# A change to a kernel

A Trainium2 kernel in Tile for eight cores. Each change is traced through the code before it is run; then its result is given, and at the end why.

## The inputs

From the reference program:

~~~python
kernel_name = 'mk_xattn_ffn_d1_seqx_r2_09bacb'
~~~

The reference program's inputs, by name, type and shape, before any split over the cores:

~~~text
x: bfloat16 [2, 2048, 512]
ctx_1024: bfloat16 [2, 128, 512]
L0_xattn_Wq: bfloat16 [512, 512]
L0_xattn_bq: bfloat16 [512]
L0_xattn_Wk: bfloat16 [512, 512]
L0_xattn_bk: bfloat16 [512]
L0_xattn_Wv: bfloat16 [512, 512]
L0_xattn_bv: bfloat16 [512]
L0_xattn_Wo: bfloat16 [512, 512]
L0_xattn_bo: bfloat16 [512]
L0_ffn_router_w: bfloat16 [16, 512]
L0_ffn_correction_bias: bfloat16 [16]
L0_ffn_gate_w: bfloat16 [16, 512, 128]
L0_ffn_up_w: bfloat16 [16, 512, 128]
L0_ffn_down_w: bfloat16 [16, 128, 512]
L0_ffn_shared_gate_w: bfloat16 [1024, 512]
L0_ffn_shared_up_w: bfloat16 [1024, 512]
L0_ffn_shared_down_w: bfloat16 [512, 1024]
~~~

## The kernel

This version passes the check below.

~~~python
import numpy as np
import ml_dtypes
import concourse.bass as bass
from concourse import mybir
from concourse.libnrt import PhysicalAddress
from concourse.replica_groups import get_dma_mask_from_physical, logical_to_physical_core_id
F32 = mybir.dt.float32
BF = mybir.dt.bfloat16
ALU = mybir.AluOpType
ACTF = mybir.ActivationFunctionType
AX = mybir.AxisListType
L = 2048
SCALE = 0.25 / 512.0
EPS = 1e-5
def input_shard_spec():
    return {
        "x": ("core_a", ("core_b", "hbm"), None),
        "ctx_1024": ("core_a", None, None),
    }
def _constants():
    n = np.arange(L)
    h = np.zeros(L)
    odd = n % 2 == 1
    h[odd] = (2.0 / L) / np.tan(np.pi * n[odd] / L)
    q = np.arange(128)
    idx = (128 * np.arange(16)[None, :, None] + q[None, None, :] - q[:, None, None]) % L
    t = -h[idx].astype(np.float32)
    hi = t.astype(ml_dtypes.bfloat16)
    lo = (t - hi.astype(np.float32)).astype(ml_dtypes.bfloat16)
    hilb = np.stack([hi, lo], 1).reshape(128, 2 * 2048)
    sel = np.zeros((2, 80, 3, 48))
    for r in range(8):
        b, qq = divmod(r, 4)
        for m in range(2):
            for c in range(5):
                g = (4 * qq - 1 + m + c) % 16
                for v, i in enumerate((g, 15 - g, (16 - g) % 16)):
                    sel[b, 10 * r + 5 * m + c, v, i] += 1
                    sel[b, 10 * r + 5 * m + c, v, [16 + i, 32 + i]] += 1 - 2 * m
    sel = sel.reshape(2 * 80, 144).astype(np.float32)
    pick = np.zeros((4, 16, 5))
    for qq in range(4):
        for a in range(5):
            pick[qq, (4 * qq - 1 + a) % 16, a] = 1
    pick = pick.reshape(64, 5).astype(ml_dtypes.bfloat16)
    return hilb, sel, pick
def kernel(tc, ins, outs):
    nc = tc.nc
    out = outs[0]
    groups = [list(range(8))]
    hilb_np, sel_np, pick_np = _constants()
    hilb_d = nc.inline_tensor(hilb_np, name="c_hilb")
    sel_d = nc.inline_tensor(sel_np, name="c_sel")
    pick_d = nc.inline_tensor(pick_np, name="c_pick")
    gsk = nc.dram_tensor("gsk", [128 * 770], F32)
    combd = nc.dram_tensor("combd", [16, 512], BF)
    pid_sp = nc.sync.partition_id()
    V, A, P, G, SP = nc.vector, nc.scalar, nc.tensor, nc.gpsimd, nc.sync
    from contextlib import ExitStack
    with ExitStack() as es:
        es.enter_context(tc.manual_schedule())
        wp = es.enter_context(tc.sbuf_pool(name="wp", bufs=1))
        ps = es.enter_context(tc.psum_pool(name="ps", bufs=1))
        natcm = tc.sbuf_pool(name="nat", bufs=1)
        nat = natcm.__enter__()
        EARLY = {"sg_n", "su_n", "sd_n", "hilb", "sk", "wk_t", "wq_t", "wv_t", "wqT", "gsb", "wo_t", "x_t", "xT",
                 "rsb", "nmb", "ahi", "alo", "khi", "klo", "k32", "ctxT", "ctx_t", "prodb", "prod", "lnb", "vocT2", "bo_b", "xcT", "s32", "v32", "vT"}
        def T(shape, dt, name, **kw):
            return (nat if name in EARLY else wp).tile(shape, dt, name=name, **kw)
        def PS(name, dt=F32, cols=512, tag="t"):
            return ps.tile([128, cols], dt, name=name, tag=tag, bufs=4)
        anti = T([128, 128], BF, "anti")
        ident = T([128, 128], BF, "ident")
        ident32 = T([128, 128], F32, "ident32")
        onehot = T([128, 10, 10], F32, "onehot")
        blk = T([16, 16, 16], F32, "blk")
        inv512b = T([128, 128], BF, "inv512b")
        ones32 = T([128, 16], F32, "ones32")
        inv512 = T([128, 1], F32, "inv512")
        epsc = T([128, 1], F32, "epsc")
        warm = T([128, 512], BF, "warm", tag="wv")
        V.memset(warm[:], 0.0)
        V.memset(epsc[:], EPS)
        V.memset(inv512b[:], 1.0 / 512)
        V.memset(inv512[:], 1.0 / 512)
        V.memset(ones32[:], 1.0)
        def pat(t, pattern, base, mult):
            G.memset(t, 0.0)
            G.affine_select(out=t, in_=t, compare_op=ALU.not_equal, fill=1.0, base=base, pattern=pattern,
                            channel_multiplier=mult)
        pat(anti[:], [[1, 128]], -127, 1)
        pat(ident[:], [[-1, 128]], 0, 1)
        pat(ident32[:], [[-1, 128]], 0, 1)
        pat(blk[:], [[-1, 16], [0, 16]], 0, 1)
        G.memset(onehot[:], 0.0)
        for c in range(10):
            G.memset(onehot[:, c, c:c + 1], 1.0)
        gsb = T([128, 768], F32, "gsb")
        G.memset(gsb[:, 0:128], 0.0)
        G.memset(gsb[:, 640:768], 0.0)
        dT = T([10, 256], F32, "dT")
        G.memset(dT[:, 128:129], 0.0)
        A.preload_act_table_set("natural_log_exp_and_others")
        ctx_t = T([128, 512], BF, "ctx_t")
        SP.dma_start(out=ctx_t[:], in_=ins["ctx_1024"][0])
        wk_t = T([128, 4, 512], BF, "wk_t", tag="re")
        SP.dma_start(out=wk_t[:], in_=ins["L0_xattn_Wk"][:, :].rearrange("(p k) n -> p k n", p=128))
        wq_t = T([128, 4, 512], BF, "wq_t")
        SP.dma_start(out=wq_t[:], in_=ins["L0_xattn_Wq"][:, :].rearrange("(p k) n -> p k n", p=128))
        bkv = T([128, 2, 4], BF, "bkv")
        A.dma_start(out=bkv[:, 0, :], in_=ins["L0_xattn_bk"][:].rearrange("(p j) -> p j", j=4))
        x_t = T([128, 4, 512], BF, "x_t")
        SP.dma_start(out=x_t[:], in_=ins["x"][0].rearrange("(i p) c -> p i c", p=128))
        A.dma_start(out=bkv[:, 1, :], in_=ins["L0_xattn_bv"][:].rearrange("(p j) -> p j", j=4))
        bo_c = T([128, 4], BF, "bo_c")
        A.dma_start(out=bo_c[:], in_=ins["L0_xattn_bo"][:].rearrange("(p k) -> p k", k=4))
        rw_n = T([16, 512], BF, "rw_n")
        A.dma_start(out=rw_n[:], in_=ins["L0_ffn_router_w"][:, :])
        wv_t = T([128, 4, 512], BF, "wv_t")
        SP.dma_start(out=wv_t[:], in_=ins["L0_xattn_Wv"][:, :].rearrange("(p k) n -> p k n", p=128))
        bo_b = T([128, 512], BF, "bo_b")
        SP.dma_start(out=bo_b[:], in_=ins["L0_xattn_bo"][:].partition_broadcast(128))
        wo_t = T([128, 4, 512], BF, "wo_t")
        SP.dma_start(out=wo_t[:], in_=ins["L0_xattn_Wo"][:, :].rearrange("(p k) n -> p k n", p=128))
        hilb = T([128, 2, 16, 128], BF, "hilb")
        sg_n = T([128, 8, 512], BF, "sg_n")
        sg_v = ins["L0_ffn_shared_gate_w"][:, :].rearrange("(j q) c -> q j c", q=128)
        SP.dma_start(out=sg_n[:], in_=sg_v)
        sel = T([80, 3, 48], F32, "sel")
        SP.dma_start(out=sel[:].rearrange("r v c -> r (v c)"), in_=sel_d[bass.ds(pid_sp // 4 * 80, 80), :])
        pick = T([16, 5], BF, "pick")
        SP.dma_start(out=pick[:], in_=pick_d[bass.ds(pid_sp % 4 * 16, 16), :])
        cb_b = T([128, 16], BF, "cb_b")
        SP.dma_start(out=cb_b[:], in_=ins["L0_ffn_correction_bias"][:].partition_broadcast(128))
        su_n = T([128, 8, 512], BF, "su_n")
        sd_n = T([128, 4, 1024], BF, "sd_n")
        su_v = ins["L0_ffn_shared_up_w"][:, :].rearrange("(j q) c -> q j c", q=128)
        hilb_v = hilb_d[:, :].rearrange("p (h d r) -> p h d r", h=2, d=16)
        SP.dma_start(out=hilb[:, 0], in_=hilb_v[:, 0])
        def rsqrt(dst, var, name, n, scale=1.0):
            ln = T([128, n], F32, name, **({"tag": "rc"} if n == 512 else {}))
            A.activation(ln[:], var, ACTF.Ln, bias=epsc[:], scale=scale)
            A.activation(dst, ln[:], ACTF.Exp, scale=-0.5)
        def cols4(w, k, j):
            return w[:, k, :].rearrange("p (q j) -> p j q", j=4)[:, j, :]
        def csplit(w, k):
            return w.rearrange("t (p k) -> t k p", k=4)[:, k, :]
        sgT = T([128, 8, 4, 128], BF, "sgT")
        suT = T([128, 8, 4, 128], BF, "suT")
        sdT = T([128, 8, 512], BF, "sdT")
        def shared_batch(n, ev, tag="acc"):
            w, h = divmod(n, 4)
            pp = PS(f"p_s{n}", BF, 1024, tag=tag)
            for jj in range(2):
                for k in range(4):
                    o = 128 * (4 * jj + k)
                    j = 2 * h + jj
                    src = sd_n[:, k, 128 * j:128 * j + 128] if w == 2 else csplit((sg_n, su_n)[w][:, j, :], k)
                    P.transpose(pp[:, o:o + 128], src, ident[:])
            def evacuate(ev):
                if w == 2:
                    ev(sdT[:, 2 * h:2 * h + 2, :], pp[:].rearrange("p (j c) -> p j c", j=2))
                else:
                    ev((sgT, suT)[w][:, 2 * h:2 * h + 2], pp[:].rearrange("p (j k c) -> p j k c", j=2, k=4))
            if ev is None:
                return evacuate
            evacuate(ev)
        pwarm = PS("p_warm", tag="acc")
        for i in range(5):
            P.matmul(pwarm[:], warm[:, 0:128], warm[:], start=True, stop=True)
        p1 = PS("p_ctx", BF, 1024)
        for k in range(4):
            P.transpose(p1[:, 128 * k:128 * k + 128], csplit(ctx_t[:], k), anti[:])
        ctxT = T([128, 4, 128], BF, "ctxT")
        V.tensor_copy(ctxT[:], p1[:, 0:512].rearrange("p (k s) -> p k s", k=4))
        for i in range(4):
            P.matmul(pwarm[:, 0:256], warm[:, 0:128], warm[:, 0:256], start=True, stop=True)
        bkv32 = T([128, 2, 4], F32, "bkv32")
        V.tensor_copy(bkv32[:, 0], bkv[:, 0])
        pk = PS("p_k")
        for j in range(4):
            for k in range(4):
                P.matmul(pk[:, 128 * j:128 * j + 128], cols4(wk_t, k, j), ctxT[:, k, :], start=k == 0, stop=k == 3)
        k32 = T([128, 4, 128], F32, "k32", tag="ra")
        V.tensor_tensor(k32[:], pk[:].rearrange("p (j s) -> p j s", j=4),
                        bkv32[:, 0, :].unsqueeze(2).to_broadcast([128, 4, 128]), ALU.add)
        khi = T([128, 4, 128], BF, "khi")
        A.copy(khi[:], k32[:])
        klo = T([128, 4, 128], BF, "klo")
        V.tensor_tensor(klo[:], k32[:], khi[:], ALU.subtract)
        wqT = T([128, 4, 4, 128], BF, "wqT")
        for h in range(2):
            pw = PS(f"p_wq{h}", BF, 1024)
            for jj in range(2):
                for k in range(4):
                    o = 128 * (4 * jj + k)
                    P.transpose(pw[:, o:o + 128], cols4(wq_t, k, 2 * h + jj), ident[:])
            (A.copy, V.tensor_copy)[h](wqT[:, 2 * h:2 * h + 2], pw[:].rearrange("p (j k c) -> p j k c", j=2, k=4))
        xT = T([128, 4, 512], BF, "xT")
        st1 = T([128, 4, 6], F32, "st1")
        mv1 = T([128, 4, 2], F32, "mv1")
        for i in range(2):
            V.bn_stats(st1[:, i, :], x_t[:, i, :])
        for h in range(2):
            px = PS(f"p_x{h}", BF, 1024, tag="acc")
            for kk in range(2):
                for i in range(4):
                    o = 512 * kk + 128 * i
                    P.transpose(px[:, o:o + 128], csplit(x_t[:, i, :], 2 * h + kk), ident[:])
            A.copy(xT[:, 2 * h:2 * h + 2, :], px[:].rearrange("p (k t) -> p k t", k=2))
        for i in range(2, 4):
            V.bn_stats(st1[:, i, :], x_t[:, i, :])
        for i in range(4):
            V.bn_aggr(mv1[:, i, :], st1[:, i, :])
        nmean = T([128, 4], BF, "nmean")
        V.tensor_scalar(nmean[:], mv1[:, :, 0], -1.0, None, ALU.mult)
        rs1 = T([128, 4], F32, "rs1")
        pa = PS("p_a")
        for k in range(4):
            for j in range(4):
                P.matmul(pa[:, 128 * k:128 * k + 128], wqT[:, j, k, :], khi[:, j, :], start=j == 0, stop=False)
                P.matmul(pa[:, 128 * k:128 * k + 128], wqT[:, j, k, :], klo[:, j, :], start=False, stop=j == 3)
        rwc = T([16, 512], F32, "rwc", tag="rd")
        rsum = T([16, 2], F32, "rsum")
        A.activation(rwc[:], rw_n[:], ACTF.Identity, accum_out=rsum[:, 0:1])
        A.mul(rsum[:, 1:2], rsum[:, 0:1], -1.0 / 512)
        ahi = T([128, 4, 128], BF, "ahi")
        pav = pa[:].rearrange("p (k s) -> p k s", k=4)
        A.copy(ahi[:], pav)
        rsqrt(rs1[:], mv1[:, :, 1], "rs1l", 4)
        alo = T([128, 4, 128], BF, "alo")
        V.tensor_tensor(alo[:], pav, ahi[:], ALU.subtract)
        rs1h = T([128, 2, 4], BF, "rs1h")
        V.tensor_copy(rs1h[:, 0], rs1[:])
        V.tensor_tensor(rs1h[:, 1], rs1[:], rs1h[:, 0], ALU.subtract)
        asum32 = T([128, 128], F32, "asum32")
        V.tensor_reduce(asum32[:], pa[:].rearrange("p (k s) -> p s k", k=4), AX.X, ALU.add)
        asum = T([128, 128], BF, "asum")
        V.tensor_copy(asum[:], asum32[:])
        pv = PS("p_v", tag="acc")
        def values(j0, j1):
            for j in range(j0, j1):
                for k in range(4):
                    P.matmul(pv[:, 128 * j:128 * j + 128], cols4(wv_t, k, j), ctxT[:, k, :], start=k == 0, stop=k == 3)
        values(0, 2)
        A.activation(rwc[:], rw_n[:], ACTF.Identity, bias=rsum[:, 1:2])
        pgs = [PS(f"p_g{v}") for v in range(2)]
        halves = [slice(256 * v, 256 * v + 256) for v in range(2)]
        for v in range(2):
            for k in range(4):
                P.matmul(pgs[v][:, 0:256], ahi[:, k, :], xT[:, k, halves[v]], start=k == 0, stop=False)
        pmb = PS("p_mb", tag="acc")
        for i in range(4):
            P.matmul(pmb[:, 128 * i:128 * i + 128], nmean[:, i:i + 1].to_broadcast([128, 128]), ident[:], start=True, stop=True)
        nmb = T([128, 512], BF, "nmb")
        A.copy(nmb[:], pmb[:])
        prs = PS("p_rs", tag="acc")
        for i in range(4):
            for h in range(2):
                P.matmul(prs[:, 128 * i:128 * i + 128], rs1h[:, h, i:i + 1].to_broadcast([128, 128]), ident[:], start=h == 0, stop=h == 1)
        rsb = T([128, 512], F32, "rsb", tag="rc")
        A.copy(rsb[:], prs[:])
        gdst = gsk[0:128 * 768].rearrange("(s f) -> s f", f=768)
        for v in range(2):
            for k in range(4):
                P.matmul(pgs[v][:, 0:256], alo[:, k, :], xT[:, k, halves[v]], start=False, stop=False)
            P.matmul(pgs[v][:, 0:256], asum[:], nmb[:, halves[v]], start=False, stop=True)
            V.tensor_tensor(gsb[:, 128 + 256 * v:384 + 256 * v], pgs[v][:, 0:256], rsb[:, halves[v]], ALU.mult)
            SP.dma_start(out=gdst[:, 384 * v:384 * v + 384], in_=gsb[:, 384 * v:384 * v + 384])
        SP.dma_start(out=hilb[:, 1], in_=hilb_v[:, 1])
        sk = T([128, 2, 640], F32, "sk")
        SP.dma_start(out=sk[:, 0, :], in_=bass.AP(gsk, 127, [[767, 128], [1, 640]]))
        SP.dma_start(out=sk[:, 1, :], in_=bass.AP(gsk, 1, [[769, 128], [1, 640]]))
        xb = T([128, 4, 512], F32, "xb")
        for i in range(4):
            G.tensor_tensor(xb[:, i, :], x_t[:, i, :], bo_b[:], ALU.add)
        xcT = T([128, 4, 512], BF, "xcT", tag="re")
        for k in range(4):
            G.tensor_tensor(xcT[:, k, :], xT[:, k, :], nmb[:], ALU.add)
        SP.dma_start(out=su_n[:, 0:4], in_=su_v[:, 0:4])
        SP.dma_start(out=su_n[:, 4:8], in_=su_v[:, 4:8])
        ga, ua, da = [], [], []
        def load_experts(q, upto):
            es_ = slice(4 * q, 4 * q + 4)
            if len(ga) <= q:
                ga.append(T([128, 4, 4, 128], BF, f"ga{q}"))
                SP.dma_start(out=ga[q][:], in_=ins["L0_ffn_gate_w"][es_].rearrange("e (p k) h -> p e k h", p=128))
                ua.append(T([128, 4, 4, 128], BF, f"ua{q}"))
                SP.dma_start(out=ua[q][:], in_=ins["L0_ffn_up_w"][es_].rearrange("e (p k) h -> p e k h", p=128))
            if upto == 3:
                da.append(T([128, 4, 512], BF, f"da{q}"))
                SP.dma_start(out=da[q][:], in_=ins["L0_ffn_down_w"][es_].rearrange("e h c -> h e c"))
        V.tensor_copy(bkv32[:, 1], bkv[:, 1])
        values(2, 4)
        rwh = T([16, 2, 512], BF, "rwh")
        A.copy(rwh[:, 0], rwc[:])
        for n in range(3):
            shared_batch(n, A.copy)
        v32 = T([128, 4, 128], F32, "v32", tag="rb")
        V.tensor_tensor(v32[:], pv[:].rearrange("p (j s) -> p j s", j=4),
                        bkv32[:, 1, :].unsqueeze(2).to_broadcast([128, 4, 128]), ALU.add)
        vT = T([128, 2, 4, 128], BF, "vT")
        V.tensor_copy(vT[:, 0], v32[:])
        V.tensor_tensor(vT[:, 1], v32[:], vT[:, 0], ALU.subtract)
        V.tensor_tensor(rwh[:, 1], rwc[:], rwh[:, 0], ALU.subtract)
        pvo = PS("p_vo", tag="acc")
        for h in range(2):
            for j in range(4):
                P.matmul(pvo[:], vT[:, h, j, :], wo_t[:, j, :], start=h == 0 and j == 0, stop=h == 1 and j == 3)
        prw = PS("p_rw", BF, 1024, tag="acc")
        for h in range(2):
            for k in range(4):
                P.transpose(prw[:, 64 * h + 16 * k:64 * h + 16 * k + 16], csplit(rwh[:, h, :], k), ident[0:16, 0:16])
        rwT = T([128, 2, 4, 16], BF, "rwT")
        A.copy(rwT[:].rearrange("p h k e -> p (h k e)"), prw[:, 0:128])
        st2 = T([128, 4, 6], F32, "st2")
        mv2 = T([128, 4, 2], F32, "mv2")
        def xb_stats(i0, i1):
            for i in range(i0, i1):
                V.bn_stats(st2[:, i, :], xb[:, i, :])
        xb_stats(0, 2)
        vst = T([128, 6], F32, "vst")
        vmv = T([128, 2], F32, "vmv")
        V.bn_stats(vst[:], pvo[:])
        V.bn_aggr(vmv[:], vst[:])
        voc = T([128, 512], BF, "voc")
        vocl = T([128, 512], BF, "vocl")
        V.tensor_scalar(voc[:], pvo[:], vmv[:, 0:1], None, ALU.subtract)
        V.scalar_tensor_tensor(vocl[:], pvo[:], vmv[:, 0:1], voc[:], ALU.subtract, ALU.subtract)
        shared_batch(3, A.copy)
        vo = T([128, 512], BF, "vo", tag="wv")
        A.copy(vo[:], pvo[:])
        xb_stats(2, 4)
        for i in range(4):
            V.bn_aggr(mv2[:, i, :], st2[:, i, :])
        plog = PS("p_log")
        plv = plog[:, 0:64].rearrange("p (i e) -> p i e", i=4)
        for h in range(2):
            for k in range(4):
                P.matmul(plv, bo_c[:, k:k + 1].to_broadcast([128, 128]),
                         rwT[:, h, k, :].unsqueeze(1).to_broadcast([128, 4, 16]), start=h == 0 and k == 0, stop=False)
        for i in range(4):
            for h in range(2):
                for k in range(4):
                    P.matmul(plog[:, 16 * i:16 * i + 16], xT[:, k, 128 * i:128 * i + 128], rwT[:, h, k, :], start=False, stop=False)
        pd = PS("p_d")
        for c in range(10):
            o = 128 * (c % 5)
            P.matmul(pd[0:10, 0:128], onehot[:, c, :], sk[:, c // 5, o:o + 128], start=c == 0, stop=c == 9)
        V.tensor_copy(dT[:, 0:128], pd[0:10, 0:128])
        V.tensor_copy(dT[:, 129:256], pd[0:10, 127:0:-1])
        pvt = PS("p_vt", BF, 1024, tag="acc")
        for h in range(2):
            for k in range(4):
                P.transpose(pvt[:, 512 * h + 128 * k:512 * h + 128 * k + 128], csplit((voc, vocl)[h][:], k), ident[:])
        vocT2 = T([128, 2, 4, 128], BF, "vocT2")
        A.mul(vocT2[:, 0].rearrange("p k s -> p (k s)"), pvt[:, 0:512], 2.0)
        V.tensor_scalar(vocT2[:, 1].rearrange("p k s -> p (k s)"), pvt[:, 512:1024], 2.0, None, ALU.mult)
        shared_batch(4, A.copy)
        shared_batch(5, A.copy)
        hl = [(h, g, k) for (h, g) in ((0, 0), (0, 1), (1, 0)) for k in range(4)]
        def value_products():
            pq = PS("p_q", tag="acc")
            pgq = PS("p_gq")
            for n, (h, g, k) in enumerate(hl):
                P.matmul(pq[:, 0:128], vocT2[:, h, k, :], vocT2[:, g, k, :], start=n == 0, stop=n == 11)
            for h in range(2):
                for k in range(4):
                    P.matmul(pq[:, 128:129], vocT2[:, h, k, :], bo_c[:, k:k + 1], start=h == 0 and k == 0, stop=h == 1 and k == 3)
            for n, (h, g, k) in enumerate(hl):
                P.matmul(pq[:, 144:160], vocT2[:, h, k, :], rwT[:, g, k, :], start=n == 0, stop=n == 11)
            for k in range(4):
                P.matmul(pgq[:], vocT2[:, 0, k, :], xT[:, k, :], start=k == 0, stop=False)
            return pq, pgq
        def value_tail(pq):
            qh = T([128, 2, 128], BF, "qh")
            V.tensor_scalar(qh[:, 0], pq[:, 0:128], 0.25, None, ALU.mult)
            V.scalar_tensor_tensor(qh[:, 1], pq[:, 0:128], 0.25, qh[:, 0], ALU.mult, ALU.subtract)
            vbo2 = T([128, 1], F32, "vbo2")
            V.tensor_copy(vbo2[:], pq[:, 128:129])
            vorw = T([128, 2, 16], BF, "vorw")
            V.tensor_scalar(vorw[:, 0], pq[:, 144:160], 0.5, None, ALU.mult)
            V.scalar_tensor_tensor(vorw[:, 1], pq[:, 144:160], 0.5, vorw[:, 0], ALU.mult, ALU.subtract)
            return qh, vbo2, vorw
        dall = T([80, 256], F32, "dall")
        with tc.collective(replica_groups=groups, shared_outs=[dall[:]], sems=1) as cc:
            (recv,) = cc.sems
            inc = cc.remote_dma_broadcast_einops(dall[:], dT[:], remote_sem=recv, repeat="R p c -> S (R p) c")
            cc.wait_inc(recv, inc, acquire=[dall[:]])
        bst = T([128, 6], F32, "bst")
        bmv = T([128, 2], F32, "bmv")
        V.bn_stats(bst[:], bo_b[:])
        V.bn_aggr(bmv[:], bst[:])
        mv2h = T([128, 2, 4], BF, "mv2h")
        V.tensor_copy(mv2h[:, 0], mv2[:, :, 1])
        V.tensor_tensor(mv2h[:, 1], mv2[:, :, 1], mv2h[:, 0], ALU.subtract)
        boc = T([128, 4], F32, "boc")
        V.tensor_scalar(boc[:], bo_c[:], bmv[:, 0:1], None, ALU.subtract)
        gate = T([1, 4], F32, "gate")
        SP.dma_start(out=gate[:], in_=dall[0:1, 0:4])
        SP.dma_start(out=sd_n[:], in_=ins["L0_ffn_shared_down_w"][:, :].rearrange("(m p) h -> p m h", p=128))
        load_experts(0, 2)
        def keep_warm(n):
            pw_ = PS("p_keep", tag="acc")
            for _ in range(n):
                P.matmul(pw_[:], ident[:], xcT[:, 0, :], start=True, stop=True)
        zf = T([128, 2, 32], BF, "zf")
        pz, py = PS("p_z"), PS("p_y")
        for (t, o, c0, c1) in ((pz, 0, 16, 48), (py, 32, 0, 16)):
            for n, (v, lo, wd) in enumerate(((0, 0, 128), (2, 0, 1), (1, 128, 128))):
                P.matmul(t[0:wd, o:o + c1 - c0], dall[:, lo:lo + wd], sel[:, v, c0:c1], start=n == 0, stop=n == 2 and t is pz)
        V.tensor_copy(zf[:, 0], pz[:, 0:32])
        V.tensor_tensor(zf[:, 1], pz[:, 0:32], zf[:, 0], ALU.subtract)
        keep_warm(1)
        for d in range(16):
            P.matmul(py[:, 32:48], hilb[:, 1, d, :], zf[:, 0, 16 - d:32 - d], start=False, stop=False)
        for d in range(16):
            P.matmul(py[:, 0:32].rearrange("p (h i) -> p h i", h=2), hilb[:, 0, d, :], zf[:, :, 16 - d:32 - d], start=False, stop=d == 15)
        keep_warm(1)
        corr = T([128, 16], F32, "corr")
        V.tensor_reduce(corr[:], py[:, 0:48].rearrange("p (h i) -> p i h", h=3), AX.X, ALU.add)
        pc = PS("p_c")
        pyv = pc[0:16, 0:128]
        P.transpose(pyv, corr[:], ident32[:])
        cT = T([16, 128], F32, "cT")
        NEG = -3.0e38
        cand = T([16, 16], F32, "cand")
        tmp1 = T([16, 128], F32, "tmp1")
        V.max(cand[:, 0:8], pyv)
        V.match_replace(tmp1[:], cand[:, 0:8], pyv, NEG)
        V.max(cand[:, 8:16], tmp1[:])
        cb = T([16, 16, 16], F32, "cb")
        V.tensor_tensor(cb[:], cand[:].unsqueeze(1).to_broadcast([16, 16, 16]), blk[:], ALU.mult)
        shared_batch(6, A.copy)
        A.copy(cT[:], pyv)
        shared_batch(7, V.tensor_copy)
        keep_warm(1)
        pt = PS("p_t")
        P.matmul(pt[0:16, 0:256], ones32[0:16, 0:16], cb[:].rearrange("p a b -> p (a b)"), start=True, stop=True)
        v16 = T([16, 16], F32, "v16")
        tmp2 = T([16, 256], F32, "tmp2")
        nmx = T([16, 1], F32, "nmx")
        e15 = T([16, 15], F32, "e15")
        den = T([16, 1], F32, "den")
        eall = T([16, 128], F32, "eall")
        rden = T([16, 1], F32, "rden")
        wsel = T([16, 128], F32, "wsel")
        wbf = T([16, 2, 128], BF, "wbf")
        pq, pgq = value_products()
        V.max(v16[:, 0:8], pt[0:16, 0:256])
        V.match_replace(tmp2[:], v16[:, 0:8], pt[0:16, 0:256], NEG)
        V.tensor_scalar(nmx[:], v16[:, 0:1], -SCALE, None, ALU.mult)
        V.max(v16[:, 8:16], tmp2[:])
        A.activation(eall[:], cT[:], ACTF.Exp, bias=nmx[:], scale=SCALE)
        A.activation(e15[:], v16[:, 0:15], ACTF.Exp, bias=nmx[:], scale=SCALE, accum_out=den[:])
        V.scalar_tensor_tensor(wsel[:], cT[:], v16[:, 14:15], eall[:], ALU.is_ge, ALU.mult)
        V.reciprocal(rden[:], den[:])
        V.tensor_scalar(wbf[:, 0], wsel[:], rden[:], None, ALU.mult)
        V.scalar_tensor_tensor(wbf[:, 1], wsel[:], rden[:], wbf[:, 0], ALU.mult, ALU.subtract)
        w1 = T([1, 2, 640], BF, "w1")
        for h in range(2):
            pwa, pwb = PS(f"p_wa{h}", tag="t" if h == 0 else "acc"), PS(f"p_wb{h}", tag="t" if h == 0 else "acc")
            for a in range(5):
                dst = pwa[0:1, 128 * a:128 * a + 128] if a < 3 else pwb[0:1, 128 * a - 384:128 * a - 256]
                P.matmul(dst, pick[:, a:a + 1], wbf[:, h], start=True, stop=True)
            V.tensor_copy(w1[:, h, 0:384], pwa[0:1, 0:384])
            A.copy(w1[:, h, 384:640], pwb[0:1, 0:256])
        sTf = T([128, 2, 512], BF, "sTf")
        sT, sTl = sTf[:, 0], sTf[:, 1]
        w1a = w1[:]
        for h in range(2):
            (SP, A)[h].dma_start(out=sTf[:, h], in_=bass.AP(w1a.tensor, w1a.offset + 640 * h + 1, [[w1a.ap[0][0], 1], [1, 128], [1, 512]]))
        qh, vbo2, vorw = value_tail(pq)
        load_experts(0, 3)
        for q in range(1, 4):
            load_experts(q, 3)
        for k in range(4):
            P.matmul(pgq[:], vocT2[:, 1, k, :], xT[:, k, :], start=False, stop=False)
        pe2 = PS("p_e2")
        for i in range(4):
            for h in range(2):
                P.matmul(pe2[:, 128 * i:128 * i + 128], mv2h[:, h, i:i + 1].to_broadcast([128, 128]), ident[:], start=i == 0 and h == 0, stop=False)
        shared_batch(8, A.copy)
        shared_batch(9, V.tensor_copy)
        P.matmul(pgq[:], qh[:, 0, :], sT, start=False, stop=False)
        P.matmul(pgq[:], qh[:, 1, :], sT, start=False, stop=False)
        px1 = [None] * 4
        def x1_mm(k):
            px1[k] = PS(f"p_x1{k}", tag="acc")
            P.matmul(px1[k][:], ident[:], xcT[:, k, :], start=True, stop=False)
            P.matmul(px1[k][:], csplit(voc[:], k), sT, start=False, stop=True)
        x1_mm(3)
        P.matmul(pgq[:], qh[:, 0, :], sTl, start=False, stop=True)
        prodb = T([128, 512], BF, "prodb")
        prod = T([128, 512], F32, "prod", tag="rb")
        s32 = T([128, 512], F32, "s32", tag="ra")
        x1f = T([128, 512], F32, "x1f", tag="rd")
        V.scalar_tensor_tensor(prodb[:], pgq[:], vbo2[:], sT, ALU.add, ALU.mult)
        G.tensor_tensor(s32[:], sT, sTl, ALU.add)
        A.activation(x1f[:], px1[3][:], ACTF.Identity, bias=boc[:, 3:4])
        transpose10 = shared_batch(10, None, "t")
        P.matmul(pe2[:], inv512b[:], prodb[:], start=False, stop=True)
        transpose11 = shared_batch(11, None, "t")
        for k in range(3):
            x1_mm(k)
        rstdb = T([128, 512], F32, "rstdb")
        rsqrt(rstdb[:], pe2[:], "lnb", 512)
        transpose11(A.copy)
        A.preload_act_table_set("silu_and_others")
        V.scalar_tensor_tensor(prod[:], pgq[:], vbo2[:], s32[:], ALU.add, ALU.mult)
        prodh = T([128, 2, 512], BF, "prodh")
        V.tensor_copy(prodh[:, 0], prod[:])
        transpose10(V.tensor_copy)
        xhT = T([128, 4, 512], BF, "xhT")
        G.tensor_tensor(xhT[:, 3, :], x1f[:], rstdb[:], ALU.mult)
        for k in range(3):
            V.scalar_tensor_tensor(xhT[:, k, :], px1[k][:], boc[:, k:k + 1], rstdb[:], ALU.add, ALU.mult)
        G.tensor_tensor(prodh[:, 1], prod[:], prodh[:, 0], ALU.subtract)
        vcol = T([128, 4], F32, "vcol")
        rs2 = T([128, 4], F32, "rs2")
        mhalf = T([128, 4], F32, "mhalf")
        G.memset(mhalf[:], -0.5)
        def token_scale():
            for i in range(4):
                for n, (a, h) in enumerate(((sT, 0), (sT, 1), (sTl, 0))):
                    P.matmul(plog[:, 16 * i:16 * i + 16], a[:, 128 * i:128 * i + 128], vorw[:, h, :], start=False, stop=False)
            for i in range(4):
                for h in range(2):
                    P.matmul(plog[:, 64 + i:65 + i], prodh[:, h, 128 * i:128 * i + 128], inv512b[:, 0:1], start=False, stop=i == 3 and h == 1)
            V.tensor_tensor(vcol[:], plog[:, 64:68], mv2[:, :, 1], ALU.add)
            V.tensor_scalar(vcol[:], vcol[:], EPS, None, ALU.add)
            G.tensor_tensor(rs2[:], vcol[:], mhalf[:], ALU.pow)
        route = []
        def R(eng, fn, *a, **kw):
            route.append(lambda: getattr(eng, fn)(*a, **kw))
        lg = T([128, 4, 16], F32, "lg")
        th = T([128, 4, 16], F32, "th")
        sc = T([128, 4, 16], F32, "sc")
        R(V, "tensor_tensor", lg[:], plv, rs2[:].unsqueeze(2).to_broadcast([128, 4, 16]), ALU.mult)
        R(A, "activation", th[:], lg[:], ACTF.Tanh, scale=0.5)
        R(V, "tensor_scalar", sc[:], th[:], 0.5, 0.5, ALU.mult, ALU.add)
        cb32 = T([128, 16], F32, "cb32")
        R(V, "tensor_copy", cb32[:], cb_b[:])
        sb = T([128, 4, 16], F32, "sb")
        R(V, "tensor_tensor", sb[:], sc[:], cb32[:].unsqueeze(1).to_broadcast([128, 4, 16]), ALU.add)
        def second(src, n, name):
            v = src.rearrange("p n (a b) -> p n a b", a=2)
            mx = T([128, n, 2], F32, name + "mx")
            mn = T([128, n, 2], F32, name + "mn")
            R(V, "tensor_tensor", mx[:], v[:, :, :, 0], v[:, :, :, 1], ALU.max)
            R(V, "tensor_tensor", mn[:], v[:, :, :, 0], v[:, :, :, 1], ALU.min)
            t1 = T([128, n], F32, name + "t1")
            a = T([128, n], F32, name + "a")
            b = T([128, n], F32, name + "b")
            R(V, "tensor_tensor", t1[:], mx[:, :, 0], mx[:, :, 1], ALU.max)
            R(V, "tensor_tensor", a[:], mx[:, :, 0], mx[:, :, 1], ALU.min)
            R(V, "tensor_tensor", b[:], mn[:, :, 0], mn[:, :, 1], ALU.max)
            R(V, "tensor_tensor", a[:], a[:], b[:], ALU.max)
            return t1, a
        t1, t2 = second(sb[:].rearrange("p i (g e) -> p (i g) e", g=4), 16, "ra")
        gs = T([128, 16], F32, "gs")
        R(V, "tensor_tensor", gs[:], t1[:], t2[:], ALU.add)
        _, g2 = second(gs[:].rearrange("p (i g) -> p i g", g=4), 4, "rb")
        gm = T([128, 4, 4], F32, "gm")
        R(V, "tensor_tensor", gm[:], gs[:].rearrange("p (i g) -> p i g", g=4), g2[:].unsqueeze(2).to_broadcast([128, 4, 4]), ALU.is_ge)
        R(V, "tensor_scalar", gm[:], gm[:], -1.0, 1.0e30, ALU.add, ALU.mult)
        msk = T([128, 4, 16], F32, "msk")
        R(V, "tensor_tensor", msk[:].rearrange("p i (g e) -> p (i g) e", g=4), sb[:].rearrange("p i (g e) -> p (i g) e", g=4),
          gm[:].rearrange("p i g -> p (i g)").unsqueeze(2).to_broadcast([128, 16, 4]), ALU.add)
        m8 = T([128, 4, 8], F32, "m8")
        for i in range(4):
            R(V, "max", m8[:, i, :], msk[:, i, :])
        wv = T([128, 4, 16], F32, "wv")
        R(V, "tensor_tensor", wv[:], msk[:], m8[:, :, 3:4].to_broadcast([128, 4, 16]), ALU.is_ge)
        R(V, "tensor_tensor", wv[:], wv[:], sc[:], ALU.mult)
        ws = T([128, 4], F32, "ws")
        R(V, "tensor_reduce", ws[:], wv[:], AX.X, ALU.add)
        R(V, "tensor_scalar", ws[:], ws[:], 1e-20, None, ALU.add)
        R(V, "reciprocal", ws[:], ws[:])
        comb = T([128, 4, 16], F32, "comb")
        R(V, "tensor_tensor", comb[:], wv[:], ws[:].unsqueeze(2).to_broadcast([128, 4, 16]), ALU.mult)
        cmT = T([16, 512], BF, "cmT")
        state = {}
        def comb_out():
            pcm = PS("p_cm")
            for i in range(4):
                P.transpose(pcm[0:16, 128 * i:128 * i + 128], comb[:, i, :], ident32[:])
            A.copy(cmT[:], pcm[0:16, :])
            SP.dma_start(out=combd[:, :], in_=cmT[:])
            for q in range(2):
                SP.dma_start(out=cbb[:, 8 * q:8 * q + 8, :], in_=combd[8 * q:8 * q + 8, :].partition_broadcast(128))
        natcm.__exit__(None, None, None)
        lp = es.enter_context(tc.sbuf_pool(name="lp", bufs=1, reuse_waits="tile"))
        hp = es.enter_context(tc.sbuf_pool(name="hp", bufs=3, reuse_waits="tile"))
        cbb = lp.tile([128, 16, 512], BF, name="cbb")
        SPLIT = 12
        GROUPS = ((0, 256), (256, 384), (384, 512))
        work = [(n, 0, 512) for n in range(SPLIT)]
        for (a, b) in GROUPS:
            work += [(n, a, b) for n in range(SPLIT, 24)]
        PIECES = [(0, 256, 0, 512), (256, 384, 0, 512), (384, 512, 0, 256), (384, 512, 256, 512)]
        landed = [lp.tile([128, 7, (b - a) // 128, c1 - c0], BF, name=f"landed{a}_{c0}") for (a, b, c0, c1) in PIECES]
        def memsets():
            for t in landed:
                G.memset(t[:].rearrange("p r i c -> p (r i c)"), 0.0)
        acc = [PS(f"acc{i}", tag="acc") for i in range(4)]
        def weights(n):
            if n < 8:
                return sgT[:, n], suT[:, n], sdT[:, n, :]
            e = n - 8
            return ga[e // 4][:, e % 4], ua[e // 4][:, e % 4], da[e // 4][:, e % 4, :]
        def gate_up(idx):
            n, a, b = work[idx]
            w = b - a
            gw, uw, _ = weights(n)
            if w == 512:
                pgt, put = PS(f"pg{idx}"), PS(f"pu{idx}")
                pgt, put = pgt[:], put[:]
            else:
                pgu = PS(f"pgu{idx}")
                pgt, put = pgu[:, 0:w], pgu[:, 256:256 + w]
            order = [(pgt, gw, k) for k in range(4)] + [(put, uw, k) for k in range(4)]
            if idx == 0:
                order = [(t, m, k) for k in (0, 1, 3, 2) for (t, m) in ((pgt, gw), (put, uw))]
            for (t, m, k) in order:
                P.matmul(t, m[:, k, :], xhT[:, k, a:b], start=k == 0, stop=k == (2 if idx == 0 else 3))
            sl = hp.tile([128, 512], F32, name="sl")
            A.activation(sl[:, 0:w], pgt, ACTF.Silu)
            if a == 384:
                hh = hp.tile([128, 128], BF, name="hq", bufs=24 - SPLIT)
            else:
                hh = hp.tile([128, 512], BF, name="hh", bufs=4)
            if n < 8:
                V.tensor_tensor(hh[:, 0:w], put, sl[:, 0:w], ALU.mult)
            else:
                h0 = hp.tile([128, 512], BF, name="h0")
                V.tensor_tensor(h0[:, 0:w], put, sl[:, 0:w], ALU.mult)
                V.tensor_tensor(hh[:, 0:w], h0[:, 0:w], cbb[:, n - 8, a:b], ALU.mult)
            return hh
        of = out[:, :, :].rearrange("b (q i p) c -> p (b q) i c", i=4, p=128)
        def down(idx, hh):
            n, a, b = work[idx]
            dw = weights(n)[2]
            if a == 384:
                late.append((hh, dw))
                P.matmul(accl[0][:, 0:256], hh[:, 0:128], dw[:, 0:256], start=n == SPLIT, stop=n == 23)
                if n == 23:
                    send(2, [accl[0][:, 0:256]])
                    for m, (h, d) in enumerate(late):
                        P.matmul(accl[1][:, 0:256], h[:, 0:128], d[:, 256:512], start=m == 0, stop=m == len(late) - 1)
                    send(3, [accl[1][:, 0:256]])
                return
            for i in range(a // 128, b // 128):
                P.matmul(acc[i][:], hh[:, 128 * i - a:128 * i - a + 128], dw, start=n == 0, stop=n == 23 or (i == 3 and n == SPLIT - 1))
            if n == SPLIT - 1:
                V.tensor_tensor(xb[:, 3, :], acc[3][:], xb[:, 3, :], ALU.add)
                accl.append(PS("accl0", tag="acc"))
            if n == 23:
                send(0 if a == 0 else 1, [acc[i][:] for i in range(a // 128, b // 128)])
                if a == 256:
                    accl.append(PS("accl1", tag="acc"))
        late, accl = [], []
        def send(g, src):
            a, b, c0, c1 = PIECES[g]
            lo, hi, dst = a // 128, b // 128, landed[g]
            og = lp.tile([128, hi - lo, c1 - c0], BF, name=f"og{g}")
            for i in range(lo, hi):
                V.tensor_tensor(og[:, i - lo, :], src[i - lo], xb[:, i, c0:c1], ALU.add)
            for arm in tc.SwitchCoreId([mybir.EngineType.Pool], n=128):
                rank = arm.logical % 8
                phys = [logical_to_physical_core_id(arm.logical - rank + r, arm.node_id_4) % 128 for r in range(8)]
                masks = [get_dma_mask_from_physical(phys[r], phys[0]) for r in range(8)]
                home = PhysicalAddress.from_phys(phys[0], node_id=arm.node_id_4)
                if rank == 0:
                    cc.wait_entry_barrier(synchronizes=[dst[:]])
                    cc.wait_inc(cc.sems[g], sum(bin(m).count("1") for m in masks[1:]), acquire=[dst[:]])
                else:
                    cc.remote_dma(dst[:, rank - 1].rearrange("p i c -> p (i c)"), og[:].rearrange("p i c -> p (i c)"),
                                  remote_sem=cc.sems[g], pid=home.pnc, routing_id=home.rid, dma_engine_mask=masks[rank])
            for i in range(lo, hi):
                SP.dma_start(out=of[:, 0, i, c0:c1], in_=og[:, i - lo, :])
            for i in range(lo, hi):
                SP.dma_start(out=of[:, 1:8, i, c0:c1], in_=dst[:, :, i - lo, :])
        pending = [(0, gate_up(0))]
        token_scale()
        memsets()
        cc = es.enter_context(tc.collective(replica_groups=groups, shared_outs=[t[:] for t in landed], sems=len(landed)))
        ri = 0
        for idx in range(1, len(work)):
            for f in route[ri:ri + 10] if idx > 1 else ():
                f()
                ri += 1
            if idx == 2:
                for i in range(4):
                    P.matmul(acc[i][:], sT[:, 128 * i:128 * i + 128], vo[:], start=False, stop=False)
            if idx == 6:
                comb_out()
            pending.append((idx, gate_up(idx)))
            lag = 1 if work[idx][2] - work[idx][1] == 512 else 2
            while len(pending) > lag:
                down(*pending.pop(0))
        for one in pending:
            down(*one)
~~~

## The check

Each version is built for the chip and then run in the instruction-level simulator with its race detector on. The run must end, and the outputs must be finite and agree with the reference within bounds. A version can fail by a data race, a semaphore race, a deadlock, NaN or inf, wrong values, a read of memory that it has not written, or a refusal by the build. The simulator fills memory that was never written with NaN and refuses most reads of bytes that still belong to an earlier tile. Tile gives a tile its slot at its first write; tiles of one tag take their slots in the order in which the code first writes them, while other ready work may be reordered; a deadlock over slots is found when the kernel is built.

## Change 1, to the kernel above

~~~diff
--- before.py
+++ after.py
@@ -570,7 +570,7 @@
         m8 = T([128, 4, 8], F32, "m8")
         for i in range(4):
             R(V, "max", m8[:, i, :], msk[:, i, :])
-        wv = T([128, 4, 16], F32, "wv")
+        wv = T([128, 4, 16], F32, "rwv")
         R(V, "tensor_tensor", wv[:], msk[:], m8[:, :, 3:4].to_broadcast([128, 4, 16]), ALU.is_ge)
         R(V, "tensor_tensor", wv[:], wv[:], sc[:], ALU.mult)
         ws = T([128, 4], F32, "ws")
@@ -580,12 +580,22 @@
         comb = T([128, 4, 16], F32, "comb")
         R(V, "tensor_tensor", comb[:], wv[:], ws[:].unsqueeze(2).to_broadcast([128, 4, 16]), ALU.mult)
         cmT = T([16, 512], BF, "cmT")
+        cnt = T([1, 5, 16], F32, "cnt")
+        zrow = T([1, 128], BF, "zrow")
+        V.memset(zrow[:], 0.0)
+        used = T([1, 5, 16], mybir.dt.int32, "used")
         state = {}
         def comb_out():
-            pcm = PS("p_cm")
+            pcm, pcn = PS("p_cm"), PS("p_cn")
+            P.matmul(pcn[0:1, 0:64], ones32[:, 0:1], comb[:].rearrange("p i e -> p (i e)"), start=True, stop=True)
             for i in range(4):
                 P.transpose(pcm[0:16, 128 * i:128 * i + 128], comb[:, i, :], ident32[:])
             A.copy(cmT[:], pcm[0:16, :])
+            V.tensor_copy(cnt[:, 1:5], pcn[0:1, 0:64].rearrange("p (i e) -> p i e", i=4))
+            V.tensor_tensor(cnt[:, 1], cnt[:, 1], cnt[:, 2], ALU.add)
+            V.tensor_tensor(cnt[:, 0], cnt[:, 3], cnt[:, 4], ALU.add)
+            V.tensor_tensor(cnt[:, 0], cnt[:, 0], cnt[:, 1], ALU.add)
+            V.tensor_scalar(used[:], cnt[:], 0.0, None, ALU.is_gt)
             SP.dma_start(out=combd[:, :], in_=cmT[:])
             for q in range(2):
                 SP.dma_start(out=cbb[:, 8 * q:8 * q + 8, :], in_=combd[8 * q:8 * q + 8, :].partition_broadcast(128))
@@ -593,11 +603,14 @@
         lp = es.enter_context(tc.sbuf_pool(name="lp", bufs=1, reuse_waits="tile"))
         hp = es.enter_context(tc.sbuf_pool(name="hp", bufs=3, reuse_waits="tile"))
         cbb = lp.tile([128, 16, 512], BF, name="cbb")
-        SPLIT = 12
+        FIRST = list(range(7)) + [8 + e for e in range(5)]
+        REST = [8 + e for e in range(5, 16)] + [7]
         GROUPS = ((0, 256), (256, 384), (384, 512))
-        work = [(n, 0, 512) for n in range(SPLIT)]
+        ROWS = {(0, 512): 0, (0, 256): 1, (256, 384): 3, (384, 512): 4}
+        flags = {}
+        work = [(n, 0, 512) for n in FIRST]
         for (a, b) in GROUPS:
-            work += [(n, a, b) for n in range(SPLIT, 24)]
+            work += [(n, a, b) for n in REST]
         PIECES = [(0, 256, 0, 512), (256, 384, 0, 512), (384, 512, 0, 256), (384, 512, 256, 512)]
         landed = [lp.tile([128, 7, (b - a) // 128, c1 - c0], BF, name=f"landed{a}_{c0}") for (a, b, c0, c1) in PIECES]
         def memsets():
@@ -622,12 +635,24 @@
             order = [(pgt, gw, k) for k in range(4)] + [(put, uw, k) for k in range(4)]
             if idx == 0:
                 order = [(t, m, k) for k in (0, 1, 3, 2) for (t, m) in ((pgt, gw), (put, uw))]
-            for (t, m, k) in order:
-                P.matmul(t, m[:, k, :], xhT[:, k, a:b], start=k == 0, stop=k == (2 if idx == 0 else 3))
+            def products():
+                for (t, m, k) in order:
+                    P.matmul(t, m[:, k, :], xhT[:, k, a:b], start=k == 0, stop=k == (2 if idx == 0 else 3))
+            if n < 8:
+                products()
+            else:
+                flags[idx] = nc.values_load(used[0:1, ROWS[a, b], n - 8:n - 7], engines=[mybir.EngineType.PE], min_val=0, max_val=1,
+                                            skip_runtime_bounds_check_because="a comparison result, 0 or 1")
+                for arm in tc.Switch({mybir.EngineType.PE: flags[idx]}, n=2):
+                    if arm == 1:
+                        products()
+                    else:
+                        for t in (pgt, put):
+                            P.matmul(t, inv512b[0:1, :], xhT[0:1, 0, a:b], start=True, stop=True)
             sl = hp.tile([128, 512], F32, name="sl")
             A.activation(sl[:, 0:w], pgt, ACTF.Silu)
             if a == 384:
-                hh = hp.tile([128, 128], BF, name="hq", bufs=24 - SPLIT)
+                hh = hp.tile([128, 128], BF, name="hq", bufs=len(REST))
             else:
                 hh = hp.tile([128, 512], BF, name="hh", bufs=4)
             if n < 8:
@@ -639,27 +664,46 @@
             return hh
         of = out[:, :, :].rearrange("b (q i p) c -> p (b q) i c", i=4, p=128)
         def down(idx, hh):
+            if work[idx][0] < 8:
+                return contribute(idx, hh)
+            for arm in tc.Switch({mybir.EngineType.PE: flags[idx]}, n=2):
+                if arm == 1:
+                    contribute(idx, hh)
+        def contribute(idx, hh):
             n, a, b = work[idx]
             dw = weights(n)[2]
             if a == 384:
-                late.append((hh, dw))
-                P.matmul(accl[0][:, 0:256], hh[:, 0:128], dw[:, 0:256], start=n == SPLIT, stop=n == 23)
-                if n == 23:
-                    send(2, [accl[0][:, 0:256]])
-                    for m, (h, d) in enumerate(late):
-                        P.matmul(accl[1][:, 0:256], h[:, 0:128], d[:, 256:512], start=m == 0, stop=m == len(late) - 1)
-                    send(3, [accl[1][:, 0:256]])
-                return
-            for i in range(a // 128, b // 128):
-                P.matmul(acc[i][:], hh[:, 128 * i - a:128 * i - a + 128], dw, start=n == 0, stop=n == 23 or (i == 3 and n == SPLIT - 1))
-            if n == SPLIT - 1:
+                P.matmul(accl[0][:, 0:256], hh[:, 0:128], dw[:, 0:256], start=False, stop=n == REST[-1])
+            else:
+                for i in range(a // 128, b // 128):
+                    P.matmul(acc[i][:], hh[:, 128 * i - a:128 * i - a + 128], dw, start=n == 0,
+                             stop=n == REST[-1])
+        late, accl = [], []
+        def finish(idx, hh):
+            n, a, b = work[idx]
+            if a == 384:
+                late.append((idx, hh))
+            if idx == len(FIRST) - 1:
+                P.matmul(acc[3][:], sT[:, 384:512], vo[:], start=False, stop=True)
                 V.tensor_tensor(xb[:, 3, :], acc[3][:], xb[:, 3, :], ALU.add)
                 accl.append(PS("accl0", tag="acc"))
-            if n == 23:
+                P.matmul(accl[0][:, 0:256], zrow[:], xhT[0:1, 0, 0:256], start=True, stop=False)
+            if n == REST[-1] and a < 384:
                 send(0 if a == 0 else 1, [acc[i][:] for i in range(a // 128, b // 128)])
                 if a == 256:
                     accl.append(PS("accl1", tag="acc"))
-        late, accl = [], []
+                    P.matmul(accl[1][:, 0:256], zrow[:], xhT[0:1, 0, 0:256], start=True, stop=False)
+            if n == REST[-1] and a == 384:
+                send(2, [accl[0][:, 0:256]])
+                for (i, h) in late:
+                    dw = weights(work[i][0])[2]
+                    if i not in flags:
+                        P.matmul(accl[1][:, 0:256], h[:, 0:128], dw[:, 256:512], start=False, stop=True)
+                        continue
+                    for arm in tc.Switch({mybir.EngineType.PE: flags[i]}, n=2):
+                        if arm == 1:
+                            P.matmul(accl[1][:, 0:256], h[:, 0:128], dw[:, 256:512], start=False, stop=False)
+                send(3, [accl[1][:, 0:256]])
         def send(g, src):
             a, b, c0, c1 = PIECES[g]
             lo, hi, dst = a // 128, b // 128, landed[g]
@@ -687,17 +731,20 @@
         cc = es.enter_context(tc.collective(replica_groups=groups, shared_outs=[t[:] for t in landed], sems=len(landed)))
         ri = 0
         for idx in range(1, len(work)):
-            for f in route[ri:ri + 10] if idx > 1 else ():
+            for f in route[ri:ri + 15] if idx > 1 else ():
                 f()
                 ri += 1
             if idx == 2:
-                for i in range(4):
+                for i in range(3):
                     P.matmul(acc[i][:], sT[:, 128 * i:128 * i + 128], vo[:], start=False, stop=False)
-            if idx == 6:
+            if idx == 5:
                 comb_out()
             pending.append((idx, gate_up(idx)))
             lag = 1 if work[idx][2] - work[idx][1] == 512 else 2
             while len(pending) > lag:
-                down(*pending.pop(0))
+                one = pending.pop(0)
+                down(*one)
+                finish(*one)
         for one in pending:
             down(*one)
+            finish(*one)
~~~

### Trace

**1. Hunks in order.**
- `wv` becomes `"rwv"`: the 256-byte routing tile leaves the tag `"wv"` that `warm` and `vo` use.
- New `cnt`, `zrow` and `used` in `wp`. `comb_out` gains `pcn` (tag "t"), a count matmul, four Vector operations and one comparison.
- `SPLIT` becomes `FIRST` and `REST`, with `ROWS` and `flags`.
- `gate_up`: expert products go into an arm of a PE switch; the other arm writes the banks with K=1 matmuls. `hq` has `len(REST)` buffers.
- `down` wraps `contribute` in a switch. `finish` holds the unconditional part: the last `vo` product on `acc[3]`, zero starts of `accl[0]` and `accl[1]`, the sends and the late loop.
- Driver: 15 route operations per trip, `vo` at idx 2 for three banks only, `comb_out` at idx 5.

**2. The rename.** `vo` carries `tag="wv"`. It is now read again at `P.matmul(acc[3][:], sT[:, 384:512], vo[:], ...)`, long after the routing has run. Would a routing write need that slot first? Under the old name it would. The new name gives the routing tile a slot of its own, and no other tile is called `rwv`.

**3. Route count.** `lg` to `sb` are 5, `second` 6 (11), `gs` 12, `second` 18, `gm` 20, `msk` 21, `m8` 25, `wv` 27, `ws` 30, `comb` 31. Trips 2, 3 and 4 run 15, 15 and 1. So `comb` is issued before `comb_out` at idx 5. The first expert is `FIRST[7]` = 8 at idx 7, so `used` and `cbb` both have writers before their first reads.

**4. Flags.** `pcn[0:1, 0:64]` is a fp32 product of [128,1] and [128,64], all 64 columns in one bank. The copy fills `cnt` rows 1 to 4 with token blocks 0 to 3. Row 1 becomes blocks 0+1, row 0 becomes (2+3)+(0+1), and rows 3 and 4 stay blocks 2 and 3. `ROWS` maps (0,256) to 1, (256,384) to 3, (384,512) to 4 and the whole range to 0. All five rows are written before `V.tensor_scalar(used[:], ...)`; row 2 is written but not selected. Each Vector operation has one PSUM input at most. The weights are not negative, so a zero sum means that every contribution skipped is zero.

**5. Slots of tag "t" in `comb_out`.** `pcn` is first written before `pcm`. At idx 5 the four slots may hold pg3, pu3, pg4 and pu4. Their readers, the Silu and the multiplications, were issued earlier and need nothing from `comb_out`, so slots come free.

**6. The skipped arm of `gate_up`.** It writes `pgt` and `put` with `inv512b[0:1, :]` and `xhT[0:1, 0, a:b]`: bf16, K=1, M=128, N=w, all 128 partitions. At w=256 or 128 both lie in one bank, `pgu`. Does the second `start=True` spoil the first? The Trainium skill's PSUM page says such a start clears bits over the bank, not data, and neither half accumulates afterwards. Silu therefore reads finite written values in either arm. `hh` is then finite and the false arm of `down` does not read it.

**7. `accl[0]` takes a slot early.** It is now first written in `finish(11)`, while `acc[0]` to `acc[2]` are still open. If slots went strictly round, it would need `acc[0]`'s slot and PE would wait on its own later work. Is that the allocation? `plog` in tag "t" stays live from before `pd`, `pz`, `py`, `pc` and `pt` until the `lg` operation at idx 2; with four strict slots `pc` would block for ever in the passing code. Free slots are thus taken as they are released. `acc[3]`'s last access is the `xb[:, 3, :]` addition, just before, and that needs only earlier PE work. No cycle follows.

**8. `accl[1]`.** idx 35 is (7, 256, 384), popped at idx 37 under lag 2. By then `send(0)` has been issued, at idx 25, and `send(1)` stands just ahead of the new tile. The gate products of 36 and 37 are already issued, while `down(36)` comes later, so both late banks have been started when their contributions arrive.

**9. Accumulation.** idx 0 is n=0 and starts all four `acc` banks unconditionally. The `vo` product follows `down(0)`, which ran at idx 1. The zero products cover columns 0:256 and set the bits of every later contribution, so `start=False` adds. `zrow` is memset by Vector; `xhT` row 0 is written in full. Closing products: n=7 is shared, hence unconditional, last in each group of `REST`. For `acc[3]` the closing product is the moved `vo` one, after the conditional n=12.

The late loop visits idx 36 to 47; 47 is absent from `flags` and carries `stop=True`. Each weight index occurs once per token range: `FIRST` covers 0–6 and 8–12, `REST` 13–23 and 7.

**10. Buffers held.** `late` keeps 12 `hq` tiles and 12 are given. `hh` has 4, against a lag of at most 2. The live flags at the end are 11, all on PE; the size of the register file is not printed.

**11. Space.** The additions in `wp` are 256 + 320 + 320 + 256 = 1152 bytes. Summed with 32-byte padding, `wp` is about 120672 and `nat` 87040, 207712 together. The SBUF page gives about 208 KiB usable, leaving 5280. `lp` and `hp` are 65536 together, below `nat`, so the later phase is smaller.

**12. Waits inside arms.** PE waits for `ga`, `ua`, `da`, `hh` and reused banks arise from accesses inside arms. Could an untaken arm leave a later access unordered, or a semaphore short? That would need a switch whose join assumes the taken arm's waits or counts. `tc.SwitchCoreId` in the passing `send` already has arms with unlike work on Pool, and its `dst` and `og` are used after the join. That shows unequal arms are handled in that form. How `tc.Switch` joins its arms is not printed. PE matmuls themselves finish in program order according to the TensorE page, so the unconditional n=7 product closes each bank of the `REST` groups after the earlier contributions.

**13. Weighing.** The arithmetic, slots, started banks and coverage close on printed lines. The riskiest new access is `accl[0]`'s early first write; the `xb[:, 3, :]` addition, the last reader of `acc[3]`, closes it. What remains open is the data-dependent PE switch, where a lost wait could appear as a race; no printed line shows one. The forecast is a pass.

Verdict before the run: it passes the check (chance of passing: 66 in 100).

### Result

The version passed the check.

## Why change 1 passed

A near version deadlocked:

~~~text
concourse.bass_interp.DeadlockException: Deadlock detected!
Tile wv_916 (needed by I-1047, InstTensorTensor from kernel.py::535) is waiting for a slot of tag 'wv' (without tag= or offset=, a tile's tag is its name) of pool 'wp' (bufs=1); all of that tag's slots are held by vo_496.
If the tiles on a line above must be live at the same time, raise bufs= for their tag or give some of them another tag.
Core 0, ins I-1048, InstTensorTensor from kernel.py::535 deadlocked waiting for instruction I-1047, InstTensorTensor from kernel.py::535 to complete in instruction I-1048
[cut]
~~~

From that version to this one:

~~~diff
--- before.py
+++ after.py
@@ -571,5 +571,5 @@
         for i in range(4):
             R(V, "max", m8[:, i, :], msk[:, i, :])
-        wv = T([128, 4, 16], F32, "wv")
+        wv = T([128, 4, 16], F32, "rwv")
         R(V, "tensor_tensor", wv[:], msk[:], m8[:, :, 3:4].to_broadcast([128, 4, 16]), ALU.is_ge)
         R(V, "tensor_tensor", wv[:], wv[:], sc[:], ALU.mult)
~~~

The easiest place to break is the lifetime of `vo`. It is declared with `tag="wv"` in `wp`, bufs=1. The change moves its last read to `P.matmul(acc[3][:], sT[:, 384:512], vo[:], ...)` in `finish(11)`, issued on trip 13. The routing tile is first written by route operation 26, on trip 3.

With the old name the near version closed a cycle. The first `is_ge` write of `wv` needs the slot of `vo`, and `comb` needs `wv`. The transposes of `comb_out` at idx 5 need `comb`, and the releasing product stands behind them on PE. The message says this of the tiles: "Tile wv_916 ... waiting for a slot of tag 'wv'", all "held by vo_496". I-1048 waiting for I-1047 fits the two successive operations on `wv`; the PE half of the cycle is read from the code.

The rule comes from the message: a tile's tag is its name unless `tag=` or `offset=` is given, and tiles of one tag in one pool share its slots. `T([128, 4, 16], F32, "rwv")` gives the routing tile its own slot. In the passing kernel all four `vo` products are issued at idx 2, while its ten-per-trip routing reaches `wv` only on trip 4.

The trace in hindsight. The forecast was right. Step 2 decided it: it asked whether a routing write needs the slot of `vo`, answered "Under the old name it would", and closed it with the rename. Step 13 ranked `accl[0]` as riskier; the near run broke at `wv`.

Step 11 is false: "`nat` 87040" should be 89088, so the sum "207712 together" is 209760, and "leaving 5280" is about 3,000. The kernel still fits.

Step 12 rested on how the arms join, which is not printed. For counts announced on a collective's semaphore, as in `send`, a dependent after the join waits for the largest over the arms, the join padding the others; no printed line shows how the PE switch joins its arms. The pass settles the doubt about PE registers, and in the simulator the doubt about switch joins for the arms that these inputs took; a run on a chip is not run.

To carry over. When a change moves a tile's last read later, list every tile whose tag, or default name, shares its slots, and check that no first write on the path to that read needs the slot.
